# A change to a kernel

A Trainium2 kernel in Tile. Each change is traced through the code before it is run; then its result is given, and at the end why.

## The inputs

From the reference program:

~~~python
kernel_name = 'mk_metaformer_d2_conv_nhwc128_524ca1'
~~~

The reference program's inputs, by name, type and shape:

~~~text
x: float32 [4, 64, 64, 128]
L0_conv_w_qkv: float32 [128, 384]
L0_conv_w_out: float32 [128, 128]
L0_conv_b_out: float32 [128]
L0_ffn_W: float32 [128, 128]
L0_ffn_V: float32 [128, 128]
L0_ffn_gamma: float32 [128]
L0_ffn_beta: float32 [128]
L1_conv_in_proj_w: float32 [512, 128]
L1_conv_conv_w: float32 [256, 1, 3, 3]
L1_conv_conv_b: float32 [256]
L1_conv_x_proj_w: float32 [4, 40, 256]
L1_conv_dt_proj_w: float32 [4, 256, 8]
L1_conv_dt_proj_b: float32 [4, 256]
L1_conv_A_logs: float32 [1024, 16]
L1_conv_Ds: float32 [1024]
L1_conv_norm_g: float32 [256]
L1_conv_norm_b: float32 [256]
L1_conv_out_proj_w: float32 [128, 256]
L1_ffn_gate_w: float32 [64, 128]
L1_ffn_gate_b: float32 [64]
L1_ffn_weight1: float32 [64, 129, 512]
L1_ffn_weight2: float32 [64, 513, 128]
~~~

## The kernel

This version passes the check below. Parts that the changes do not touch are left out, as marked.

~~~python
from contextlib import ExitStack
import concourse.bass as bass
import concourse.tile as tile
from concourse import mybir
from concourse._compat import with_exitstack
from concourse.masks import make_identity
F32 = mybir.dt.float32
AF = mybir.ActivationFunctionType
ALU = mybir.AluOpType
AX = mybir.AxisListType
PSUM = bass.MemoryType.PSUM
DRAM = bass.MemoryType.DRAM
P = 128
B, HW, C = 4, 64, 128
L = HW * HW
CH = 512
NCH = L // CH
RPC = CH // HW
HEADS, DH = 4, 32
D, N, R, K = 256, 16, 8, 4
ND = D // P
NB, BLOCK = 4, 114
# ... lines 23 to 38 left out
    mean = ps.tile([P, CH], F32, tag="mm", name="ln_mean")
# ... lines 40 to 46 left out
    var = ps.tile([P, CH], F32, tag="mm", name="ln_var")
# ... lines 48 to 50 left out
    nc.scalar.activation(sd, var, AF.Sqrt, bias=eps)
# ... lines 52 to 54 left out
class Norms:
    def __init__(self, nc, cst, ident, channels, banks=4):
        self.nc, self.banks = nc, banks
        self.mean_of = constant(nc, cst, 1.0 / channels, "norm_mean", (P, P))
        self.mean_at = constant(nc, cst, 0.0, "norm_mean_at", (P, NCH // 4, 32))
        self.row = cst.tile([P, NCH // 4, P], F32, name="norm_row")
        for a in range(NCH // 4):
            nc.vector.memset(self.mean_at[:, a, a : a + 1], 1.0 / channels)
            for g in range(4):
                rows = slice(32 * g, 32 * g + 32)
                at = 32 * g + a
                nc.vector.tensor_copy(
                    self.row[rows, a, :], ident[rows, at : at + 1].to_broadcast([32, P])
                )
    def begin(self, ps, bufs):
        return ps.tile([P, CH], F32, tag="norm", name="norm_var", bufs=bufs)
# ... lines 71 to 74 left out
            mean = ps.tile([P, CH], F32, tag="mm", name="norm_mean_ps", bufs=self.banks)
# ... lines 76 to 91 left out
        self.nc.scalar.activation(r, var, AF.Sqrt, bias=eps)
        self.nc.vector.reciprocal(r, r)
        return r
    def scale(self, ps, r, a, centred):
        nc = self.nc
        step = 4 if self.banks > 3 else 2
        for first in range(0, 4, step):
# ... lines 99 to 101 left out
                each[g] = ps.tile([P, CH], F32, tag="mm", name="norm_each", bufs=self.banks)
# ... lines 103 to 124 left out
def attention_of_small(ctx, tc, a, x1, flag):
    nc = tc.nc
    cst = ctx.enter_context(tc.tile_pool(name="at_c", bufs=1))
    NJ = L // P
    RING = 8
    LATER = 3
    SUMMED = 8
    ident = cst.tile([P, P], F32, name="ident")
# ... lines 133 to 157 left out
    def prepare(b, ln_b, r, big, work, ps):
# ... lines 159 to 161 left out
        sums = work.tile([P, 2, NCH], F32, tag="sums", name="sums")
# ... lines 163 to 195 left out
    def attend(stream, work, ps):
        ring = work.tile([P, RING * HEADS, CH], F32, tag="ring", name="ring", bufs=1)
# ... lines 198 to 201 left out
        def scores(tag, size):
# ... lines 203 to 223 left out
            at = 0
# ... lines 225 to 252 left out
                nc.vector.tensor_add(total, chunk_state["first"], w)
# ... lines 254 to 291 left out
        turn = 0
        while ready or to_count or to_divide or to_project or later or not state["over"]:
# ... lines 294 to 297 left out
            if counting or (to_project and ending):
                slot = ps.tile([P, 3, CH], F32, tag="sb", name="sb")
                after = []
                if counting:
                    _, chunk_state, t, total = to_count.pop(0)
# ... lines 303 to 314 left out
            for tile_done in done:
                if added(*tile_done):
                    chunk_state, t, _ = tile_done
                    to_count.append((turn + LATER, chunk_state, t, chunk_state["total"]))
# ... lines 319 to 322 left out
            if to_divide and "o" in to_divide[0] and not now:
                divided(to_divide[0])
                to_project.append(to_divide.pop(0))
# ... lines 326 to 329 left out
    ):
        kept, ahead = [], centred(0, big, work, ps)
        for b in range(B):
# ... lines 333 to 335 left out
            kept.append(prepare(b, *now, big, work, ps))
        nc.vector.tensor_mul(largest[:, 2, :], largest[:, 0, :], largest[:, 1, :])
        pt = ps.tile([P, CH], F32, tag="qk", name="bound_ps")
# ... lines 339 to 341 left out
        pt = ps.tile([P, CH], F32, tag="qk", name="bound_t_ps")
# ... lines 343 to 351 left out
    ):
        def load(b):
            got = []
            for name, d in zip("qkv", kept[b]):
                t = big.tile(list(d.shape), F32, tag=name, name=f"{name}_at_{b}")
                nc.sync.dma_start(t, d)
                got.append(t)
            return got
        def stream():
            ahead = load(0)
            for b in range(B):
                q, k, v = ahead
                for c in range(NCH):
                    if c == 1 and b + 1 < B:
                        ahead = load(b + 1)
                    yield (dict(b=b, c=c, qk=(q, k), v=v),)
        attend(stream(), work, ps)
@with_exitstack
def attention_of_any(ctx, tc, a, x1):
    nc = tc.nc
    cst = ctx.enter_context(tc.tile_pool(name="at_c", bufs=1))
    big = ctx.enter_context(tc.tile_pool(name="at_b", bufs=2))
    work = ctx.enter_context(tc.tile_pool(name="at_w", bufs=2))
    dram = ctx.enter_context(tc.tile_pool(name="at_d", bufs=2, space=DRAM))
    ps = ctx.enter_context(tc.tile_pool(name="at_p", bufs=2, space=PSUM))
    ident = cst.tile([P, P], F32, name="ident")
# ... lines 378 to 385 left out
    NJ = L // P
    def load(b):
        x = big.tile([P, L], F32, tag="x", name=f"x_{b}")
        nc.sync.dma_start(x, a["x"][:, b * L : (b + 1) * L])
        ln = big.tile([P, L], F32, tag="ln", name=f"ln_{b}", bufs=1)
        for c in range(NCH):
            layer_norm(nc, ps, work, mean_of, [x[:, chunk(c)]], [ln[:, chunk(c)]], eps6)
        return x, ln
    def heads(b, p, ln):
# ... lines 395 to 399 left out
        ):
            t = big.tile([P, L], F32, tag=name, name=f"{name}_{b}_{p}")
            sums = work.tile([P, NCH], F32, tag="sums", name="sums")
            for c in range(NCH):
                pt = ps.tile([P, CH], F32, tag="mm", name="qk_ps")
# ... lines 405 to 407 left out
                nc.scalar.activation(
                    square, t[:, chunk(c)], AF.Square, accum_out=sums[:, c : c + 1]
                )
            norm = work.tile([P, 4], F32, tag="norm", name="norm")
            nc.vector.reduce_sum(norm[:, 0:1], sums, axis=AX.X)
# ... lines 413 to 416 left out
            got.append(t)
# ... lines 418 to 421 left out
    def values(b, p, ln):
        v = big.tile([P, NJ, 2, 2 * DH], F32, tag="v", name=f"v_{b}_{p}", bufs=1)
        nc.gpsimd.memset(v[:, :, :, DH:], 1.0)
        for g in range(NJ // 8):
            pt = ps.tile([P, 8, 2, DH], F32, tag="mm", name="v_ps")
# ... lines 427 to 436 left out
    def attend(b, p, x, q, k, v):
        part = work.tile([P, 2, NJ, NCH], F32, tag="part", name="part", bufs=1)
        for t in range(NJ):
            for c in range(NCH):
# ... lines 441 to 449 left out
                nc.vector.reduce_max(part[:, :, t, c], s, axis=AX.X)
        top = work.tile([P, 2, NJ], F32, tag="top", name="top")
        nc.vector.tensor_reduce(top, part, AX.X, ALU.max, negate=True)
        for i in range(2):
            pt = ps.tile([P, CH], F32, tag="mm", name="top_ps")
# ... lines 455 to 457 left out
            line = dram.tile([NJ, P], F32, tag="line", name="line")
# ... lines 459 to 463 left out
        for c in range(NCH):
            def weights(t):
# ... lines 466 to 475 left out
                nc.scalar.activation(w, s, AF.Exp)
# ... lines 477 to 498 left out
            pt = ps.tile([P, CH], F32, tag="mm", name="o_ps")
# ... lines 500 to 506 left out
    def finish(b, x):
        nc.sync.dma_start(x1[b], x)
    units = [(b, p) for b in range(B) for p in range(2)]
    x, ln = {}, {}
    x[0], ln[0] = load(0)
    ahead = heads(0, 0, ln[0])
    for n, (b, p) in enumerate(units):
        now = *ahead, values(b, p, ln[b])
        if n + 1 < len(units):
            nb, np_ = units[n + 1]
            if nb not in x:
                x[nb], ln[nb] = load(nb)
            ahead = heads(nb, np_, ln[nb])
        attend(b, p, x[b], *now)
        if p == 1:
            finish(b, x[b])
@with_exitstack
def rnn(ctx, tc, a, x1, x2):
    nc = tc.nc
    cst = ctx.enter_context(tc.tile_pool(name="rn_c", bufs=1))
    ident = cst.tile([P, P], F32, name="ident")
# ... lines 528 to 538 left out
    work = ctx.enter_context(tc.tile_pool(name="rn_w", bufs=2))
# ... lines 540 to 542 left out
    nc.scalar.activation(t[:, 0:1], mv[:, 1:2], AF.Sqrt, bias=eps5)
# ... lines 544 to 552 left out
    with tc.tile_pool(name="rn_p", bufs=2, space=PSUM) as ps:
        pt = ps.tile([P, CH], F32, tag="one", name="guess_ps", bufs=1)
# ... lines 555 to 557 left out
        for c in range(NCH):
            for b in range(B):
                nc.scalar.activation(
# ... lines 561 to 563 left out
                    bias=guess,
                )
            for sweep in range(SWEEPS):
                for b in range(B):
# ... lines 568 to 572 left out
                    if sweep + 1 < SWEEPS:
                        nc.scalar.activation(now, s, AF.Sigmoid)
                        continue
# ... lines 576 to 591 left out
        pt = ps.tile([P, CH], F32, tag="one", name="most_ps", bufs=1)
# ... lines 593 to 599 left out
def rnn_inputs(ctx, tc, a, x1, ident, eps5, z, stats):
    nc = tc.nc
    cst = ctx.enter_context(tc.tile_pool(name="ri_c", bufs=1))
    work = ctx.enter_context(tc.tile_pool(name="ri_w", bufs=2))
    ps = ctx.enter_context(tc.tile_pool(name="ri_p", bufs=2, space=PSUM))
    norms = Norms(nc, cst, ident, C)
    w_ffn = loaded(nc, cst, a["w_ffn"], "w_ffn")
    def centred(b):
        ln = work.tile([P, L], F32, tag="ln", name="ln_o")
        var = norms.begin(ps, 2)
        for n in range(NCH // 4):
            xs = []
            for c in range(4 * n, 4 * n + 4):
                x = work.tile([P, CH], F32, tag="x", name="x_wx", bufs=8)
                nc.sync.dma_start(x, x1[b][:, chunk(c)])
                xs.append([x])
# ... lines 616 to 618 left out
    for b in range(B):
# ... lines 620 to 622 left out
        for c in range(NCH):
            if c % 4 == 0:
                norms.scale(ps, r, c // 4, [[ln[:, chunk(c + g)]] for g in range(4)])
            pt = ps.tile([P, CH], F32, tag="wx", name="wx_ps")
            nc.tensor.matmul(pt, w_ffn, ln[:, chunk(c)], start=True, stop=True)
            nc.scalar.copy(z[:, b, chunk(c)], pt)
            nc.vector.bn_stats(stats[:, b * NCH + c, :], z[:, b, chunk(c)])
def one_by_one(tc, ident, vt, z, y, x1, x2):
# ... lines 631 to 634 left out
    ):
        steps = CH // B
        seq = z.rearrange("p b t -> p t b")
        done = y.rearrange("p b t -> p t b")
        for c in range(L // steps):
            pt = ps.tile([P, steps, B], F32, tag="step", name="step")
            nc.tensor.matmul(
                pt,
                ident,
                seq[:, c * steps : (c + 1) * steps, :],
# ... lines 645 to 648 left out
            for s in range(steps):
                t = c * steps + s
# ... lines 651 to 666 left out
def selective_scan(ctx, tc, a, x2, x3):
    dram = ctx.enter_context(tc.tile_pool(name="ss_d", bufs=1, space=DRAM))
    def stored(name):
        return [
            [dram.tile([P, ND, LP], F32, tag=f"{name}{b}{o}", name=f"{name}_{b}_{o}") for o in "rc"]
# ... lines 672 to 674 left out
    gates = [
        [dram.tile([P, ND, CH], F32, tag=f"z{b}{c}", name=f"z_{b}_{c}") for c in range(NCH)]
# ... lines 677 to 682 left out
def scan_inputs(ctx, tc, a, x2, us, gates):
    nc = tc.nc
    cst = ctx.enter_context(tc.tile_pool(name="si_c", bufs=1))
    big = ctx.enter_context(tc.tile_pool(name="si_b", bufs=1))
    work = ctx.enter_context(tc.tile_pool(name="si_w", bufs=2))
    ps = ctx.enter_context(tc.tile_pool(name="si_p", bufs=3, space=PSUM))
    ident = cst.tile([P, P], F32, name="ident")
# ... lines 690 to 700 left out
    for i in range(4):
        rows = slice(32 * i, 32 * i + 32)
# ... lines 703 to 708 left out
    def centred(b):
        ln = big.tile([P, L], F32, tag="ln", name=f"ln_{b}", bufs=2)
        var = norms.begin(ps, 1)
        for n in range(NCH // 4):
            xs = []
            for c in range(4 * n, 4 * n + 4):
                x = work.tile([P, CH], F32, tag="x", name="x", bufs=6)
                nc.sync.dma_start(x, x2[b][:, chunk(c)])
                xs.append([x])
            yield
            yield
            norms.centre(ps, work, var, n, xs, [[ln[:, chunk(4 * n + g)]] for g in range(4)])
            yield
            yield
        centres[b] = ln, norms.end(work, var, eps6)
    def projected(b):
        ln, r = centres[b]
        xin = xins[b] = big.tile([P, ND, L], F32, tag="xin", name=f"xin_{b}", bufs=2)
        for c in range(NCH):
            if c % 4 == 0:
                norms.scale(ps, r, c // 4, [[ln[:, chunk(c + g)]] for g in range(4)])
            z = work.tile([P, ND, CH], F32, tag="z", name="z")
            for h in range(2 * ND):
                pt = ps.tile([P, CH], F32, tag="mm", name="in_ps")
# ... lines 733 to 740 left out
            yield
    def convolved(b):
        for h in range(ND):
            u = big.tile([P, L], F32, tag="u", name=f"u_{b}", bufs=2)
            image = xins[b][:, h, :].rearrange("p (h w) -> p h w", w=HW)
            for c0 in range(0, NCH, 4):
                if b == B - 1 and c0:
                    pt = [ps.tile([P, CH], F32, tag="mm", name="conv_ps") for _ in range(3)]
                    pt.append(ps.tile([P, CH], F32, tag="norm", name="conv_ps", bufs=1))
# ... lines 750 to 752 left out
                for n, (dy, dx) in enumerate(taps):
                    left, right = max(0, -dx), min(HW, HW - dx)
                    for i in range(4):
                        first = (c0 + i) * RPC
                        top, end = max(first, -dy), min(first + RPC, HW - dy)
                        for r in range(4):
                            rows = slice(32 * r, 32 * r + 32)
                            to = pt[r][32 * i : 32 * i + 32, :].rearrange("p (h w) -> p h w", w=HW)
                            nc.tensor.matmul(
                                to[:, top - first : end - first, left:right],
# ... lines 763 to 767 left out
                for r in range(4):
                    for i in range(4):
                        rows = slice(32 * i, 32 * i + 32)
                        nc.scalar.activation(
# ... lines 772 to 774 left out
                            bias=b_conv[rows, h, r : r + 1],
                        )
                yield
# ... lines 778 to 782 left out
            for o, t in enumerate((u, by_columns)):
# ... lines 784 to 786 left out
    for _ in centred(0):
        pass
    for b in range(-1, B):
        others = [
            step(n)
            for step, n in ((projected, b + 1), (centred, b + 2))
            if n < B
        ]
        for _ in convolved(b) if b >= 0 else range(ND * NCH // 4):
            for _ in range(2):
                for other in others:
                    next(other, None)
        for other in others:
            for _ in other:
                pass
@with_exitstack
def scans(ctx, tc, a, us, ys):
    nc = tc.nc
    cst = ctx.enter_context(tc.tile_pool(name="sc_c", bufs=1))
    work = ctx.enter_context(tc.tile_pool(name="sc_w", bufs=2))
    dram = ctx.enter_context(tc.tile_pool(name="sc_d", bufs=4, space=DRAM))
    ps = ctx.enter_context(tc.tile_pool(name="sc_p", bufs=2, space=PSUM))
    T, W, NS, Q = BLOCK, NB * BLOCK, 4, N // 4
    NW = LP // W
    TILES = Q * NB
# ... lines 812 to 818 stand in the diff
    ident32 = cst.tile([P, 32], F32, name="ident32")
    fold = cst.tile([P, HALF], F32, name="fold")
    for i in range(4):
        rows = slice(32 * i, 32 * i + 32)
        nc.vector.tensor_copy(ident32[rows], ident[rows, rows])
    for i in range(2):
        rows = slice(HALF * i, HALF * i + HALF)
        nc.vector.tensor_copy(fold[rows], ident[rows, rows])
    w_x = loaded(nc, cst, a["w_x"], "w_x")
    w_dt = cst.tile([P, K, P], F32, name="w_dt")
    one = cst.tile([P, 1], F32, name="one")
    nc.vector.reduce_sum(one, ident[:, R : R + 1 + DT_ROWS[1] : DT_ROWS[1]], axis=AX.X)
    for h, row in enumerate(DT_ROWS):
        nc.sync.dma_start(w_dt[row : row + R + 1], a["w_dt"][:, :, h * P : (h + 1) * P])
    ds = loaded(nc, cst, a["ds"], "ds")
    na = loaded(nc, cst, a["a_logs"], "a_logs")
    nc.scalar.activation(na, na, AF.Exp)
    nc.vector.tensor_scalar_mul(na, na, -1.0)
    skip = cst.tile([P, ND], F32, name="skip")
    nc.vector.reduce_sum(skip, ds.rearrange("p k h -> p h k"), axis=AX.X)
    skips = cst.tile([P, ND, HALF], F32, name="skips")
    for h in range(ND):
        nc.vector.tensor_scalar_mul(skips[:, h], fold, skip[:, h : h + 1])
    decays = cst.tile([P, RINGS[0] * 2 * LANE + 1], F32, name="decays")
    nc.vector.memset(decays, 0.0)
    states = cst.tile([P, RINGS[1] * 2 * LANE], F32, name="states")
# ... lines 845 to 855 stand in the diff
        )
        return of, other.rearrange("p (i t) -> p i t", i=NB)
    class Window:
        def __init__(self, b, k, w):
            self.b, self.k, self.w = b, k, w
            self.tokens = slice(w * W, w * W + W)
            self.back = k >= 2
            self.first = w == (NW - 1 if self.back else 0)
            self.blocks = list(range(NB))[:: -1 if self.back else 1]
            self.data = slice(0, T) if self.back else slice(1, 1 + T)
            self.into = T if self.back else 0
            self.outof = 0 if self.back else T
        def order(self, ap):
# ... lines 869 to 953 stand in the diff
                .rearrange("p s (n o) -> p (s n) o", o=1)
# ... lines 955 to 1007 stand in the diff
            idle = 2 if self.block % 2 else 1
            v = self.v
            for s, quarter in enumerate(quarters):
                for h in range(ND):
                    first = 32 * ((self.block + 2 * h) % 4)
                    rows = slice(first, first + 32)
                    bank = self.db[:, SKIP + h * LANE :][:, :LANE]
                    at = v.data.start + quarter
                    b = v.b_other if h else v.b_diag
                    nc.tensor.matmul(
                        bank.rearrange("p (n t) -> p n t", n=4)[:, :, at : at + 32],
                        v.dtu[rows, h, s, :],
                        b[rows, s, 4 * self.q : 4 * self.q + 4, :],
                        start=True,
                        stop=True,
                    )
                if y is not None:
                    rows = slice(32 * idle, 32 * idle + 32)
                    nc.tensor.matmul(
                        y[:, idle // 2, :P], zeros[rows], zeros[rows], start=False, stop=False
                    )
        def edge(self, of, at):
            return of[:, : 2 * LANE].rearrange("p (h n t) -> p h n t", h=ND, t=T + 1)[:, :, :, at]
# ... lines 1031 to 1045 stand in the diff
            nc.vector.tensor_tensor_scan(
                order(self.slot(states)),
                order(self.slot(decays, 1 if self.v.back else 0)),
                order(self.db[:, SKIP:][:, : 2 * LANE]),
                0.0,
                ALU.mult,
                ALU.add,
            )
        def carry_out(self):
# ... lines 1055 to 1061 stand in the diff
            h, to = (
                self.slot(ring).rearrange("p (l n t) -> p l n t", n=4, t=T + 1)[
                    :, :, :, self.v.data
                ]
                for ring in (states, products)
            )
            nc.gpsimd.tensor_mul(to, h, c)
    summed = [None]
    def sum_of(pair, n):
        v, q = pair[0].v, pair[0].q
# ... lines 1072 to 1111 stand in the diff
        before = todo[todo.index(v) - 1]
        if v.first:
            v.carry = work.tile([P, ND, Q, 4], F32, tag="carry", name="carry")
# ... lines 1115 to 1151 stand in the diff
                for h in range(ND):
                    for r in range(2):
                        nc.sync.dma_start(
                            v.other[HALF * r : HALF * r + HALF, h, :],
# ... lines 1156 to 1185 stand in the diff
    cst = ctx.enter_context(tc.tile_pool(name="so_c", bufs=1))
    work = ctx.enter_context(tc.tile_pool(name="so_w", bufs=2))
    ps = ctx.enter_context(tc.tile_pool(name="so_p", bufs=4, space=PSUM))
    ident = cst.tile([P, P], F32, name="ident")
    make_identity(nc, ident)
    norms = Norms(nc, cst, ident, D)
    eps5 = constant(nc, cst, 1e-5, "eps5")
    norm = loaded(nc, cst, a["norm"], "norm")
    w_out = loaded(nc, cst, a["w_out"], "w_out")
    def centred(b):
        by_columns = work.tile([P, ND, L], F32, tag="yc", name=f"yc_{b}", bufs=1)
        nc.sync.dma_start(by_columns, ys[b][1][:, :, :L])
        other = by_columns.rearrange("p d (w h) -> p d h w", w=HW)
        t = work.tile([P, ND, L], F32, tag="t", name=f"ln_y_{b}")
        var = norms.begin(ps, 2)
        for n in range(NCH // 4):
            yn = []
            for c in range(4 * n, 4 * n + 4):
                y = work.tile([P, ND, CH], F32, tag="y", name="y", bufs=5)
                nc.sync.dma_start(y, ys[b][0][:, :, chunk(c)])
                for h in range(ND):
                    rows = y[:, h].rearrange("p (h w) -> p h w", w=HW)
                    nc.vector.tensor_add(rows, rows, other[:, h, c * RPC : (c + 1) * RPC, :])
                yn.append([y[:, h] for h in range(ND)])
# ... lines 1210 to 1219 left out
    for b in range(B):
# ... lines 1221 to 1223 left out
        for c in range(NCH):
            t = ln[:, :, chunk(c)]
            if c % 4 == 0:
                norms.scale(
# ... lines 1228 to 1231 left out
            for h in range(ND):
                nc.scalar.activation(
# ... lines 1234 to 1236 left out
                    scale=norm[:, 0, h : h + 1],
                    bias=norm[:, 1, h : h + 1],
# ... lines 1239 to 1250 left out
def experts(ctx, tc, a, x3, out):
    nc = tc.nc
    cst = ctx.enter_context(tc.tile_pool(name="ex_c", bufs=1))
    big = ctx.enter_context(tc.tile_pool(name="ex_b", bufs=1))
    work = ctx.enter_context(tc.tile_pool(name="ex_w", bufs=2))
    ps = ctx.enter_context(tc.tile_pool(name="ex_p", bufs=4, space=PSUM))
    dram = ctx.enter_context(tc.tile_pool(name="ex_d", bufs=1, space=DRAM))
    ident = cst.tile([P, P], F32, name="ident")
# ... lines 1259 to 1270 left out
    for pair in range(B // 2):
        lns = []
        logits = passing.tile([P, L], F32, tag="logits", name="logits")
        for i in range(2):
            b = 2 * pair + i
            x = big.tile([P, L], F32, tag=f"x{b}", name=f"x_{b}")
            nc.sync.dma_start(x, x3[b])
            xs.append(x)
            ln = passing.tile([P, L], F32, tag=f"ln{i}", name=f"ln_{b}")
            lns.append(ln)
            var = norms.begin(ps, 1)
# ... lines 1282 to 1287 left out
            rows = slice(E * i, E * i + E)
            for c in range(NCH):
                if c % 4 == 0:
                    norms.scale(ps, r, c // 4, views[c // 2 + 1])
                pt = ps.tile([P, CH], F32, tag="mm", name="gate_ps")
# ... lines 1293 to 1296 left out
        nc.scalar.activation(logits, logits, AF.Exp, bias=t[:, 0:1], accum_out=t[:, 1:2])
# ... lines 1298 to 1301 left out
        kept = big.tile([P, L], F32, tag=f"kept{pair}", name=f"kept_{pair}")
        nc.vector.match_replace(kept, top, logits, 0.0)
        nc.vector.tensor_sub(kept, logits, kept)
        chosen.append(kept)
        accs = [ps.tile([P, E], F32, tag="acc", name="pool_ps", bufs=2) for _ in range(2)]
        for g in range(L // CH):
# ... lines 1308 to 1312 left out
            for i in range(2):
                pl = ps.tile([P, 4, P], F32, tag="mm", name="ln_t_ps")
# ... lines 1315 to 1317 left out
                nc.scalar.copy(sl, pl)
# ... lines 1319 to 1327 left out
        for i in range(2):
            nc.vector.tensor_copy(pooled[:, :, 2 * pair + i], accs[i])
    G, AHEAD = 4, 6
# ... lines 1331 to 1334 left out
    def load(n):
        if n >= 2 * SETS:
            return
        s, layer = order_of_use[n]
        w = fetched.tile([P, G, HID], F32, tag="weights", name="weights")
        nc.sync.dma_start(w, a[f"w{layer + 1}"][:, G * s : G * s + G, :])
        weights[layer * SETS + s] = w
# ... lines 1342 to 1344 left out
    for n in range(AHEAD):
        load(n)
    outs = cst.tile([P, SETS, C], F32, name="outs")
    hidden = {}
    def first_layer(s):
        pt = ps.tile([P, HID], F32, tag="mm", name="h_ps")
# ... lines 1351 to 1361 left out
    def turned(s, h):
        pt = ps.tile([P, NHC, G, 32], F32, tag="mm", name="h_t_ps")
        for n in range(NHC):
            nc.tensor.transpose(
                pt[:, n].rearrange("p g b -> p (g b)"), h[:, n : HID : NHC], ident
            )
        t = work.tile([P, NHC, G, 32], F32, tag="hidden", name="hidden", bufs=3)
        bias = b1[:, :, G * s : G * s + G].rearrange("p n (g o) -> p n g o", o=1)
        nc.vector.tensor_add(t, pt, bias.to_broadcast([P, NHC, G, 32]))
        nc.scalar.activation(t, t, AF.Gelu)
        hidden[s] = t
    def second_layer(s):
        pt = ps.tile([P, C], F32, tag="mw", name="e_ps", bufs=1)
# ... lines 1375 to 1384 left out
        nc.scalar.copy(outs[:, s, :], pt)
    hs = {}
    for s in range(SETS + 2):
        if s < SETS:
            load(2 * s + AHEAD)
            load(2 * s + 1 + AHEAD)
            hs[s] = first_layer(s)
        if 0 <= s - 1 < SETS:
            turned(s - 1, hs.pop(s - 1))
# ... lines 1394 to 1398 left out
    for pair in range(B // 2):
        t = work.tile([P, C], F32, tag="by_expert", name="by_expert")
        for i in range(2):
            for g in range(G):
                row = 32 * g + 2 * pair + i
                nc.sync.dma_start(t[E * i + g : E * i + E : G, :], turned_outs[row])
        nc.vector.tensor_add(t, t, b2)
        by_expert.append(t)
    for pair in range(B // 2):
        for c in range(NCH):
            pos = []
            for i in range(2):
                rows = slice(E * i, E * i + E)
                po = ps.tile([P, CH], F32, tag="mm", name="scatter_ps")
                nc.tensor.matmul(
                    po, by_expert[pair][rows], chosen[pair][rows, chunk(c)], start=True, stop=True
                )
                pos.append(po)
            for i in range(2):
                b = 2 * pair + i
# ... lines 1419 to 1421 left out
def model(tc, a, out):
    with tc.tile_pool(name="between", bufs=1, space=DRAM) as pool:
        def images(name):
            return [
                pool.tile([P, L], F32, tag=f"{name}{b}", name=f"{name}_{b}") for b in range(B)
# ... lines 1427 to 1432 left out
def laid_out(i):
# ... lines 1434 to 1437 left out
    def each_head(w):
        pair = heads_of(w)
        out = np.zeros((C, 2, 2, P), w.dtype)
        out[:, :, 0, : P // 2] = pair[:, :, : P // 2]
        out[:, :, 1, P // 2 :] = pair[:, :, P // 2 :]
        return out
    def apart(w):
        out = np.zeros((K, P, D), w.dtype)
        out[:, 32 : 32 + N], out[:, 64 : 64 + N] = w[:, R : R + N], w[:, R + N :]
# ... lines 1447 to 1449 left out
    def turned(w):
        return w.reshape(*w.shape[:-1], 2, 2, P // 2).swapaxes(-3, -2).reshape(*w.shape)
# ... lines 1452 to 1455 left out
    arrays = {
        "x": i["x"].reshape(B * L, C).T,
# ... lines 1458 to 1465 left out
        "w_ffn": i["L0_ffn_W"].T,
        "v_ffn": i["L0_ffn_V"].T,
        "bn": np.stack([i["L0_ffn_gamma"], i["L0_ffn_beta"]], axis=1),
        "w_in": np.concatenate([ip[:D].T, turned(ip[D:].T)], axis=1),
        "w_conv": cw.reshape(ND, P, 9).transpose(1, 0, 2),
        "b_conv": i["L1_conv_conv_b"].reshape(ND, P).T,
        "w_x": apart(i["L1_conv_x_proj_w"]).reshape(K, P, ND, P).transpose(3, 2, 0, 1),
        "w_dt": np.concatenate(
            [i["L1_conv_dt_proj_w"].transpose(2, 0, 1), i["L1_conv_dt_proj_b"][None]], axis=0
        ),
        "a_logs": i["L1_conv_A_logs"].reshape(K, ND, P, N).transpose(2, 0, 1, 3),
        "ds": i["L1_conv_Ds"].reshape(K, ND, P).transpose(2, 0, 1),
        "norm": turned(np.stack([i["L1_conv_norm_g"], i["L1_conv_norm_b"]]))
        .reshape(2, ND, P)
        .transpose(2, 0, 1),
        "w_out": turned(i["L1_conv_out_proj_w"]).reshape(C, ND, P).transpose(2, 1, 0),
        "w_gate": i["L1_ffn_gate_w"].T,
# ... lines 1483 to 1489 left out
def kernel(**inputs):
# ... lines 1491 to 1504 left out
    return np.ascontiguousarray(got.T).reshape(B, HW, HW, C)
~~~

## The check

Each version is built for the chip and then run in the instruction-level simulator with its race detector on. The run must end, and the outputs must be finite and agree with the reference within bounds. A version can fail by a data race, a semaphore race, a deadlock, NaN or inf, wrong values, a read of memory that it has not written, or a refusal by the build. The simulator fills memory that was never written with NaN and refuses most reads of bytes that still belong to an earlier tile. Tile gives a tile its slot at its first write; tiles of one tag take their slots in the order in which the code first writes them, while other ready work may be reordered; a deadlock over slots is found when the kernel is built.

## Change 1, to the kernel above

~~~diff
--- before.py
+++ after.py
@@ -812,7 +812,7 @@
     HALF = P // 2
     LANE = 4 * (T + 1)
     RINGS = 12, 4, 12
-    C_RING = 3
+    C_RING = 9
     SKIP = CH - LANE
     ident = cst.tile([P, P], F32, name="ident")
     make_identity(nc, ident)
@@ -845,11 +845,15 @@
     products = cst.tile([P, RINGS[2] * 2 * LANE], F32, name="products")
     slots = {id(ring): n for ring, n in zip((decays, states, products), RINGS)}
     zeros = constant(nc, cst, 0.0, "zeros", (P, P))
-    c_ring = cst.tile([P, C_RING * NB * 4 * T], F32, name="c_ring")
-    def lane_of(ring, p, lane):
-        return (2 * (p % slots[id(ring)]) + lane) * LANE
+    c_ring = cst.tile([P, C_RING * 4 * T], F32, name="c_ring")
+    mm = ps.tile([P, ND, CH], F32, tag="mm", name="mm", bufs=1)
+    def slot_of(ring, t):
+        n = slots[id(ring)]
+        if n % (3 * NB) == 0:
+            return (t.pair[0].g % (n // NB) * NB + t.nth) * 2 * LANE
+        return t.p % n * 2 * LANE
     def window_of(ring, rows, g, n, at, other):
-        places = [lane_of(ring, g.start + i, g.h) for i in g.v.blocks]
+        places = [slot_of(ring, g.tiles[g.v.blocks.index(i)]) + g.h * LANE for i in range(NB)]
         first = ring[rows, places[0] + n * (T + 1) + at :]
         of = bass.AP(
             ring.tensor, first.offset, [first.ap[0], [places[1] - places[0], NB], [1, T]]
@@ -869,85 +873,70 @@
             return backwards(ap) if self.back else ap
     quarters = [0, 32, 64, T - 32]
     def split(of, to):
-        of = of.rearrange("p (i t) -> p i t", i=NB)
+        of = of.rearrange("p (i t) -> p i t", t=T)
         return (
             (of[:, :, :96].rearrange("p i (s t) -> p s i t", t=32), to[:, :3]),
             (of[:, :, T - 32 :], to[:, 3]),
         )
     def project(v):
         k = v.k
-        yield 1
+        yield -BEFORE
         v.u = work.tile([P, ND, W], F32, tag="u", name="u", bufs=3)
         nc.sync.dma_start(v.u, us[v.b][k % 2][:, :, v.tokens])
-        yield 2
-        x_ps = ps.tile([P, CH], F32, tag="mm0", name="x_ps", bufs=1)
-        for h in range(ND):
+        x_ps = mm[:, 0]
+        for h, turn in enumerate((-33, -31)):
+            yield turn
             nc.tensor.matmul(
                 x_ps[:, :W], w_x[:, h, k, :], v.u[:, h, :], start=h == 0, stop=h == ND - 1
             )
-            yield 1
-        xd = work.tile([P, W], F32, tag="xd", name="xd", bufs=1)
+        yield -30
+        xd = work.tile([P, W], F32, tag="xd", name="xd", bufs=2)
         nc.scalar.activation(xd, x_ps[:, :W], AF.Identity, bias=one)
         v.c_rows = dram.tile([NB, N, T], F32, tag="c", name="c_rows")
         nc.sync.dma_start(
             v.c_rows.rearrange("i n t -> n i t"),
             xd[64 : 64 + N].rearrange("n (i t) -> n i t", i=NB),
         )
-        yield 3
+        yield -29
         b_rows = work.tile([32 + N, NS, NB, 32], F32, tag="b_rows", name="b_rows", bufs=1)
         for of, to in split(xd[32 : 32 + N], b_rows[32:]):
             nc.scalar.copy(to, of)
-        yield 3
-        pts = []
+        yield -27
+        pts = mm[:, :, :W]
         for h, row in enumerate(DT_ROWS):
             rows = slice(row, row + R + 1)
-            pt = ps.tile([P, CH], F32, tag=f"mm{h}", name="dt_ps", bufs=1)[:, :W]
-            nc.tensor.matmul(pt, w_dt[rows, k, :], xd[rows], start=True, stop=True)
-            pts.append(pt)
-        yield 1
-        e_dtu = work.tile([P, ND * NS * P], F32, tag="e", name="e_dtu", bufs=1)
-        e = e_dtu[:, : ND * W].rearrange("p (h t) -> p h t", h=ND)
-        v.dt = work.tile([P, ND, W], F32, tag="dt", name="dt")
-        for to, func in ((e, AF.Abs), (v.dt, AF.Relu)):
-            for h in range(ND):
-                nc.scalar.activation(to[:, h], pts[h], func)
-            yield 1
+            nc.tensor.matmul(pts[:, h], w_dt[rows, k, :], xd[rows], start=True, stop=True)
+        yield -26
+        e = work.tile([P, ND, W], F32, tag="e", name="e", bufs=1)
+        nc.scalar.activation(e, pts, AF.Abs)
+        yield -25
+        v.dt = work.tile([P, ND, W], F32, tag="dt", name="dt", bufs=3)
+        nc.scalar.activation(v.dt, pts, AF.Relu)
+        yield -24
         if v is todo[0]:
             nc.scalar.preload_act_table_set("natural_log_exp_and_others")
         nc.scalar.activation(e, e, AF.Exp, scale=-1.0)
-        yield 1
-        log = work.tile([P, ND, W], F32, tag="log", name="log", bufs=1)
+        yield -22
+        log_dtu = work.tile([P, ND * NS * P], F32, tag="log", name="log_dtu", bufs=1)
+        log = log_dtu[:, : ND * W].rearrange("p (h t) -> p h t", h=ND)
         nc.scalar.activation(log, e, AF.Copy, scale=-0.5, bias=1.0)
-        yield 1
-        for h in range(ND):
-            nc.scalar.activation(pts[h], e[:, h], AF.Ln, bias=1.0)
-        for h in range(ND):
-            nc.gpsimd.tensor_mul(log[:, h], log[:, h], e[:, h])
-            yield 1
-        for h in range(ND):
-            nc.vector.tensor_max(log[:, h], pts[h], log[:, h])
-            yield 1
-            nc.gpsimd.tensor_add(v.dt[:, h], v.dt[:, h], log[:, h])
-        yield 1
-        dtu = e_dtu.rearrange("p (h s i t) -> p h s i t", h=ND, s=NS, i=NB)
-        v.dtu = work.tile([P, ND, NS, P], F32, tag="dtu_t", name="dtu_t")
+        yield -21
+        nc.scalar.activation(pts, e, AF.Ln, bias=1.0)
+        nc.gpsimd.tensor_mul(log, log, e)
+        for h, turn in enumerate((-19, -18)):
+            yield turn
+            nc.vector.tensor_max(log[:, h], pts[:, h], log[:, h])
+        yield -17
+        nc.gpsimd.tensor_add(v.dt, v.dt, log)
+        yield -15
+        b_ps = mm[:, 1, : NS * N].rearrange("p (s n) -> p s n", s=NS)
+        for i in range(NS):
+            part = b_rows[32 : 32 + N, i].rearrange("n i t -> n (i t)")
+            nc.tensor.transpose(b_ps[:, i, :], part, ident[32 : 32 + N, 32 : 32 + N])
+        yield -14
         v.b_diag = work.tile([P, NS, N, 32], F32, tag="b_diag", name="b_diag")
-        b_ps = ps.tile([P, NS, N], F32, tag="mm0", name="b_ps", bufs=1)
-        def times_u(h):
-            for (dt, to), (u, _) in zip(split(v.dt[:, h], dtu[:, h]), split(v.u[:, h], dtu[:, h])):
-                nc.gpsimd.tensor_mul(to, dt, u)
-        def turned(h):
-            pt = ps.tile([P, NS, P], F32, tag="mm1", name="dtu_ps", bufs=1)
-            for i in range(NS):
-                part = dtu[:, h, i].rearrange("p i t -> p (i t)")
-                if h == 0:
-                    nc.tensor.transpose(pt[:, i, :], part, ident)
-                    continue
-                for r in range(2):
-                    to, of = (slice(HALF * x, HALF * x + HALF) for x in (r, 1 - r))
-                    nc.tensor.matmul(pt[to, i, :], part[:, of], ident, start=True, stop=True)
-            return pt
-        def diagonals(i):
+        for i, turn in ((0, -14), (2, -13)):
+            yield turn
             nc.vector.tensor_mul(
                 v.b_diag[:, i : i + 2].rearrange("p s n t -> p (s n) t"),
                 b_ps[:, i : i + 2]
@@ -955,53 +944,54 @@
                 .to_broadcast([P, 2 * N, 32]),
                 ident32.rearrange("p (o t) -> p o t", o=1).to_broadcast([P, 2 * N, 32]),
             )
-        times_u(0)
-        yield 1
-        times_u(1)
-        for i in range(NS):
-            part = b_rows[32 : 32 + N, i].rearrange("n i t -> n (i t)")
-            nc.tensor.transpose(b_ps[:, i, :], part, ident[32 : 32 + N, 32 : 32 + N])
-        yield 1
-        pt = turned(0)
-        diagonals(0)
-        yield 1
-        nc.scalar.copy(v.dtu[:, 0], pt)
-        yield 1
-        pt = turned(1)
-        diagonals(2)
-        yield 1
-        nc.scalar.copy(v.dtu[:, 1], pt)
+        yield -12
         v.b_other = work.tile([P, NS, N, 32], F32, tag="b_other", name="b_other")
         for r in range(2):
             to, of = (slice(HALF * x, HALF * x + HALF) for x in (r, 1 - r))
             nc.sync.dma_start(v.b_other[to], v.b_diag[of])
+        dtu = log_dtu.rearrange("p (s x t) -> p s x t", s=NS, t=32)
+        dt, u = (of.rearrange("p h t -> p (h t)") for of in (v.dt, v.u))
+        for (x, to), (y, _) in zip(split(dt, dtu), split(u, dtu)):
+            nc.gpsimd.tensor_mul(to, x, y)
+        yield -7
+        v.dtu = work.tile([P, ND, NS, P], F32, tag="dtu_t", name="dtu_t")
+        turned = mm.rearrange("p h (s d) -> p h s d", s=NS)
+        for i in range(NS):
+            halves = dtu[:, i].rearrange("p x t -> p (x t)")
+            nc.tensor.transpose(turned[:, 0, i, :], halves[:, :P], ident)
+        for i in range(NS):
+            halves = dtu[:, i].rearrange("p x t -> p (x t)")
+            for r in range(2):
+                to, of = (slice(HALF * x, HALF * x + HALF) for x in (r, 1 - r))
+                nc.tensor.matmul(
+                    turned[to, 1, i, :], halves[:, P:][:, of], ident, start=True, stop=True
+                )
+        yield -5
+        nc.scalar.copy(v.dtu, turned)
     class Group:
-        def __init__(self, v, h, q, start, nth):
-            self.v, self.h, self.q, self.start = v, h, q, start
-            self.c_at = nth % C_RING * NB * 4 * T
-        def load(self):
-            if self.h:
-                return
+        def __init__(self, v, h, q, g):
+            self.v, self.h, self.q, self.g = v, h, q, g
+            self.start = NB * g + g % 2
+            self.tiles = []
+        def decay(self, n):
             v = self.v
-            to = c_ring[:, self.c_at : self.c_at + NB * 4 * T]
-            nc.sync.dma_start(
-                to.rearrange("p (i t) -> p i t", i=NB),
-                v.c_rows[:, 4 * self.q : 4 * self.q + 4, :]
-                .rearrange("(o i) n t -> o i (n t)", o=1)
-                .to_broadcast([P, NB, 4 * T]),
-            )
-        def decay(self, which):
-            v = self.v
-            for n in which:
-                at = 4 * self.q + n
-                scale = na[:, v.k, self.h, at : at + 1]
-                to, dt = window_of(decays, slice(0, P), self, n, 1, v.dt[:, self.h])
-                nc.scalar.activation(to, dt, AF.Exp, scale=scale)
+            at = 4 * self.q + n
+            scale = na[:, v.k, self.h, at : at + 1]
+            to, dt = window_of(decays, slice(0, P), self, n, 1, v.dt[:, self.h])
+            nc.scalar.activation(to, dt, AF.Exp, scale=scale)
     class Tile:
         def __init__(self, p, pair, nth):
             self.p, self.pair, self.nth = p, pair, nth
             self.v, self.q = pair[0].v, pair[0].q
             self.block = self.v.blocks[nth]
+            self.c_at = p % C_RING * 4 * T
+        def load(self):
+            nc.sync.dma_start(
+                c_ring[:, self.c_at : self.c_at + 4 * T],
+                self.v.c_rows[self.block, 4 * self.q : 4 * self.q + 4, :]
+                .rearrange("(o n) t -> o (n t)", o=1)
+                .to_broadcast([P, 4 * T]),
+            )
         def fill(self):
             self.db = ps.tile([P, 2 * CH], F32, tag="db", name="db")
             y = summed[-1]
@@ -1031,15 +1021,14 @@
         def carry(self):
             return self.v.carry[:, :, self.q, :]
         def slot(self, ring, shift=0):
-            at = lane_of(ring, self.p, 0) + shift
+            at = slot_of(ring, self) + shift
             return ring[:, at : at + 2 * LANE]
-        def carry_in(self, before):
-            v = self.v
+        def carry_in(self):
             if not self.nth:
-                begin(v)
-            nc.vector.tensor_copy(
-                self.edge(self.db[:, SKIP:], v.into),
-                self.edge(before.slot(states), v.outof) if self.nth else self.carry(),
+                begin(self.v)
+            nc.scalar.copy(
+                self.edge(self.db[:, SKIP:], self.v.into),
+                self.edge(at[self.p - 2].slot(states), self.v.outof) if self.nth else self.carry(),
             )
         def scan(self):
             order = self.v.order
@@ -1055,7 +1044,7 @@
             if self.nth == NB - 1:
                 nc.scalar.copy(self.carry(), self.edge(self.slot(states), self.v.outof))
         def times_c(self):
-            first = c_ring[:, self.pair[0].c_at + self.block * 4 * T :]
+            first = c_ring[:, self.c_at :]
             c = bass.AP(
                 c_ring.tensor, first.offset, [first.ap[0], [0, ND], [T, 4], [1, T]]
             )
@@ -1072,40 +1061,47 @@
         if q == 0 and n == 0:
             v.y = ps.tile([P, 2, CH], F32, tag="y", name="y", bufs=1)
             summed.append(v.y)
-        if q == 0 and n == 0 and (v.k == 0 or v.k >= 2):
-            for r in range(2):
-                rows = slice(HALF * r, HALF * r + HALF)
-                for h in range(ND):
-                    nc.tensor.matmul(
-                        v.y[HALF * h : HALF * h + HALF, r, :W],
-                        ident[rows, rows] if v.k else skips[rows, h, :],
-                        (v.other if v.k else v.u)[rows, h, :],
-                        start=True,
-                        stop=False,
-                    )
         for r in range(2):
             rows = slice(HALF * r, HALF * r + HALF)
             for h, g in enumerate(pair):
                 y = v.y[HALF * h : HALF * h + HALF, r, :W]
-                begins = q == 0 and n == 0 and v.k == 1
+                begins = q == 0 and n == 0
                 ends = q == Q - 1 and n == 3
                 of, to = window_of(products, rows, g, n, v.data.start, y)
                 nc.tensor.matmul(to, ident[rows, rows], of, start=begins, stop=ends)
         if n == 3:
             summed.append(v.y if q < Q - 1 else None)
+    def add_other(v):
+        if v.k == 1:
+            return
+        for r in range(2):
+            rows = slice(HALF * r, HALF * r + HALF)
+            for h in range(ND):
+                nc.tensor.matmul(
+                    v.y[HALF * h : HALF * h + HALF, r, :W],
+                    ident[rows, rows] if v.k else skips[rows, h, :],
+                    (v.other if v.k else v.u)[rows, h, :],
+                    start=False,
+                    stop=False,
+                )
     def finish(v):
         v.sum = work.tile([P, ND, W], F32, tag="sum", name="sum")
         nc.scalar.copy(v.sum, v.y[:, :, :W])
         nc.sync.dma_start(ys[v.b][v.k % 2][:, :, v.tokens], v.sum)
-    todo, tiles = [], []
+    todo, pairs, at = [], [], {}
     for b in range(B):
         for k in range(K):
             for w in list(range(NW))[:: -1 if k >= 2 else 1]:
                 v = Window(b, k, w)
                 todo.append(v)
                 for q in range(Q):
-                    pair = [Group(v, h, q, len(tiles), len(tiles) // NB) for h in range(ND)]
-                    tiles += [Tile(len(tiles) + nth, pair, nth) for nth in range(NB)]
+                    pair = [Group(v, h, q, len(pairs)) for h in range(ND)]
+                    pairs.append(pair)
+                    for nth in range(NB):
+                        t = Tile(pair[0].start + 2 * nth, pair, nth)
+                        at[t.p] = t
+                        for g in pair:
+                            g.tiles.append(t)
     def begin(v):
         if hasattr(v, "carry"):
             return
@@ -1115,37 +1111,39 @@
             nc.vector.memset(v.carry, 0.0)
         else:
             v.carry = before.carry
+    BEFORE = 35
     with tc.manual_schedule():
-        BEFORE = 35
         running = []
-        made = {v: False for v in todo}
-        def forward(v):
-            wait = next(v.steps, None)
-            if wait is None:
-                made[v] = True
-            return wait or 0
-        def start(v):
-            v.steps = project(v)
-            v.wait = forward(v)
-            running.append(v)
-        def projections():
+        def projections(p):
+            nth, turn = divmod(p + BEFORE, TILES)
+            if turn == 0 and nth < len(todo):
+                v = todo[nth]
+                v.steps, v.starts = project(v), nth * TILES
+                v.goes_on = next(v.steps)
+                running.append(v)
             for v in list(running):
-                v.wait -= 1
-                if v.wait <= 0:
-                    v.wait = forward(v)
-                if made[v]:
+                while v.goes_on is not None and p - v.starts >= v.goes_on:
+                    v.goes_on = next(v.steps, None)
+                if v.goes_on is None:
                     running.remove(v)
         def decay(p):
-            p += 6
-            if p not in range(len(tiles)):
-                return
-            step = p % NB
-            pair = tiles[p - step].pair
-            if step == 0:
-                pair[0].load()
-            pair[step // 2].decay((0, 1) if step % 2 == 0 else (2, 3))
+            for g, turns in exponentials.get(p % (2 * NB), ()):
+                g += p // (2 * NB) * 2
+                if g in range(len(pairs)):
+                    for n in turns:
+                        pairs[g][n // 4].decay(n % 4)
+        exponentials = {
+            4: [(2, (0, 1, 2))],
+            5: [(2, (3, 4, 5))],
+            6: [(2, (6, 7))],
+            7: [(3, (0, 1))],
+            0: [(1, (2, 3))],
+            1: [(1, (4, 5))],
+            2: [(1, (6,))],
+            3: [(1, (7,))],
+        }
         def before(p):
-            v = todo[(p + 4) // TILES] if (p + 4) % TILES == 0 and p + 4 in range(len(tiles)) else None
+            v = todo[(p + 4) // TILES] if (p + 4) % TILES == 0 and (p + 4) // TILES in range(len(todo)) else None
             if v is not None and v.back:
                 v.other = work.tile([P, ND, W], F32, tag="sum", name="other")
                 of = ys[v.b][v.k % 2][:, :, v.tokens]
@@ -1156,30 +1154,34 @@
                             of[HALF * h : HALF * h + HALF, r, :],
                         )
         def sums(p):
-            p -= 6
-            if p in range(len(tiles)):
-                sum_of(tiles[p].pair, p % NB)
+            g, turn = divmod(p - 10, NB)
+            for g, n in ((g, 0), (g, 1)) if turn == 0 else ((g, 2), (g, 3)) if turn == 2 else ():
+                if g in range(len(pairs)):
+                    sum_of(pairs[g], n)
+            w, turn = divmod(p - 13, TILES)
+            if turn == 0 and w in range(len(todo)):
+                add_other(todo[w])
         def finished(p):
-            p -= 6 + TILES
-            if p >= 0 and p % TILES == 0:
-                finish(tiles[p].v)
-        for p in range(-BEFORE, len(tiles) + 7):
+            w, turn = divmod(p - 25, TILES)
+            if turn == 0 and w in range(len(todo)):
+                finish(todo[w])
+        for p in range(-BEFORE, max(at) + 12):
             finished(p)
-            if p + 1 in range(len(tiles)):
-                tiles[p + 1].fill()
-            if p in range(len(tiles)):
-                tiles[p].scan()
-            if p + 1 in range(len(tiles)):
-                tiles[p + 1].carry_in(tiles[p] if p >= 0 else None)
-            if p in range(len(tiles)):
-                tiles[p].carry_out()
-                tiles[p].times_c()
+            if p + 1 in at:
+                at[p + 1].fill()
+                at[p + 1].carry_in()
+            if p - 1 in at:
+                at[p - 1].carry_out()
+            if p in at:
+                at[p].scan()
+            sums(p)
+            if p in at:
+                at[p].times_c()
+            if p + 6 in at:
+                at[p + 6].load()
             before(p)
-            sums(p)
             decay(p)
-            if (turn := p + BEFORE) % TILES == 0 and turn // TILES < len(todo):
-                start(todo[turn // TILES])
-            projections()
+            projections(p)
 @with_exitstack
 def scan_outputs(ctx, tc, a, x2, ys, gates, x3):
     nc = tc.nc
~~~

### Trace

1. Hunks in order.
- `C_RING` goes from 3 to 9.
- `c_ring` becomes nine slots of 4·T. A persistent PSUM tile `mm` [P,2,512] (2 banks) replaces tags mm0/mm1. `slot_of` replaces `lane_of`.
- `project` becomes a generator of absolute turns. `xd` gets bufs 2, `dt` bufs 3, and `e` and `log_dtu` swap sizes.
- `Group`/`Tile` get new indices (`start = NB * g + g % 2`, tiles at `start + 2*nth`). C loads become one per tile.
- `carry_in` moves to ScalarE and reads `at[self.p - 2]`.
- `sum_of` starts y itself, and `add_other` comes later.
- The schedule loop is rewritten.

2. Constants: T=114, W=456, LANE=460, Q=4, TILES=16. Group 0 has p=0,2,4,6; group 1 has 5,7,9,11; group 2 has 8,10,12,14; group 3 has 13,15,17,19. Evens and odds interleave without a duplicate key, and p=1 and p=3 are absent. Every use is guarded by `in at`, and `at[self.p - 2]` is used only when `nth` is nonzero, so it exists.

3. PSUM space: db is 2 banks × 2 bufs, y 2, mm 2, so 8 banks. SBUF: `c_ring` goes from 5472 to 4104 floats (−5472 B), `xd` +1824 B, `dt` +3648 B, `e` −448 B, `log_dtu` +448 B. The sum is 0, so space is as before.

4. Do two projections clash in `mm`? Window n at turn t meets window n−1 at t+16.
- x_ps (bank 0) at −33/−31 meets −17/−15. The older window last read `pts` at −18, and its `b_ps` transposes at −15 are in bank 1, so the open x_ps sum in bank 0 keeps its bits.
- dt matmuls at −27 meet −11, after the `b_ps` reads at −14/−13.
- The older window's `turned` at −7 meets −23, after Relu at −25.
- Ln writes `pts` at −21, meeting the older copy at −5. `running` holds the older window first, so `nc.scalar.copy(v.dtu, turned)` precedes it.

In each bank, each phase ends before the next begins. Each change of row tile in a bank has a reader between.

5. SBUF tiles of `project`.
- `b_rows` (1 buf) is written at −29, meeting −13, after the transposes at −15.
- `e`: −26 meets −10, last read at −21.
- `log_dtu`: −22 meets −6, last read at −7.
- `u` (3 bufs) is reloaded by window n+3 at p=16n+13; `add_other` reads it at 16n+13, and `sums(p)` stands before `projections(p)`.
- `b_diag` (2 bufs): the new write at 16n+18 follows `fill()` of tile 16n+19 in the same iteration.
- `dtu_t`: 16n+27 against a last use at 16n+18.
- `dt`: 16n+23 against the last exponential at 16n+11.

6. Are the shapes right? `split` of 912 columns gives 8×114, and `dtu` is [P,4,8,32] with x = h·4+i. `[:, :, :96]` maps to [P,3,8,32], and the tail to [P,8,32]. All 1024 columns are written. `halves[:, :P]` is h=0. `halves[:, P:][:, of]` with swapped `to` keeps the half swap that `fill` expects in `(self.block + 2 * h) % 4`. For `xd[32:48]`, i is 4 as before. The GpSimd operands are all SBUF; `tensor_max` has one PSUM input.

7. Decays. Slots are `(g % 3 * 4 + nth) * 920`, so the stride between blocks is ±920 and `window_of`'s two-place step holds; for backward windows `blocks.index(i)` gives 3−i. Exponentials: g=0 at p=−4,−3,−2 (n 0–7) before scan 0; g=1 at −1,0,1,2,3 before scan 5; g=2 at 4,5,6 before 8; g=3 at 7..11 before 13. Reuse: even g has its last scan at 4g+6, with g+3 written from 4g+7; odd g at 4g+7, with 4g+8. Column 0 of each lane keeps the memset zero, and the +1 shift ends at the spare last column.

8. States use p%4. Scan p is read by `times_c` at p, by `carry_out` at iteration p+1, and by the carry of p+2 at iteration p+1; the overwrite comes at p+4. For tile 7 (g=1), iteration 6 fills and copies the edge from states of tile 5, scanned at iteration 5. The db slot of tile p+1 last served p−1, scanned an iteration earlier. Carries of q come from group g−4, finished eight or more turns before.

9. Products and y. The last `times_c` is at 4g+6 or 4g+7; sums run at 4g+10 and 4g+12. Group g+3 writes from 4g+12 (even) or 4g+13 (odd), and `sums(p)` precedes `times_c`. y starts at 16w+10 with n=0, one start per bank and half, each covering all 456 columns. `add_other` at 16w+13 accumulates, the last sum is at 16w+24, and `finish` is at 16w+25; the next y begins at 16w+26. The zero matmuls in `fill` see None until the first sum and after the last. The PSUM page's rule that the first start clears the bank × quadrant bits fits, since no second start falls in an open group.

10. C ring: the load of tile p+6 replaces p−3, whose product was issued three turns earlier. `c_rows` of window w, in DRAM, has its last load at 16w+13.

11. Tag `sum` (2 bufs) now holds `other(w)` from 16w−4 to 16w+13, while `other(w+1)` is first written at 16w+12. Does that block? `sum(w-1)` was written and sent out at 16w+9, so all its accessors are earlier and its slot can be released. Slots come from a free pool at first write, so only `other(w)` is still held. A strictly rotating allocator would want `other(w)`'s slot; this is the one thin place. The ys data read for `other` was finished at least eight windows earlier.

12. Loop end: max(at)=4g+7 for the last g, and the range runs to 4g+18; `finish` is at 4g+13, so it is reached. The names `at`, `pairs`, `BEFORE`, `add_other` are bound before their calls.

13. Weighing: no certain fault was found. The riskiest new access is the time-shared `mm`, closed by the older-first `for v in list(running)` with the turns of step 4. Second is the `sum` tag. The forecast is a pass.

Verdict before the run: it passes the check (chance of passing: 78 in 100).

### Result

The version passed the check. It also gave the right result on a Trainium2 chip.

## Why change 1 passed

A near version deadlocked:

~~~text
DeadlockException: Deadlock detected!
Tile e_dtu_53691 (needed by I-53692, InstActivation from kernel.py::912) is waiting for a slot of tag 'e' of pool 'sc_w' (bufs=1); all of that tag's slots are held by e_dtu_53653.
If the tiles on a line above must be live at the same time, raise bufs= for their tag or give some of them another tag.
  line 1502, in kernel: with tile.TileContext(nc) as tc:
~~~

From that version to this one:

~~~diff
--- before.py
+++ after.py
@@ -908,6 +908,5 @@
             nc.tensor.matmul(pts[:, h], w_dt[rows, k, :], xd[rows], start=True, stop=True)
         yield -26
-        e_dtu = work.tile([P, ND * NS * P], F32, tag="e", name="e_dtu", bufs=1)
-        e = e_dtu[:, : ND * W].rearrange("p (h t) -> p h t", h=ND)
+        e = work.tile([P, ND, W], F32, tag="e", name="e", bufs=1)
         nc.scalar.activation(e, pts, AF.Abs)
         yield -25
@@ -919,5 +918,6 @@
         nc.scalar.activation(e, e, AF.Exp, scale=-1.0)
         yield -22
-        log = work.tile([P, ND, W], F32, tag="log", name="log", bufs=1)
+        log_dtu = work.tile([P, ND * NS * P], F32, tag="log", name="log_dtu", bufs=1)
+        log = log_dtu[:, : ND * W].rearrange("p (h t) -> p h t", h=ND)
         nc.scalar.activation(log, e, AF.Copy, scale=-0.5, bias=1.0)
         yield -21
@@ -934,4 +934,5 @@
             part = b_rows[32 : 32 + N, i].rearrange("n i t -> n (i t)")
             nc.tensor.transpose(b_ps[:, i, :], part, ident[32 : 32 + N, 32 : 32 + N])
+        yield -14
         v.b_diag = work.tile([P, NS, N, 32], F32, tag="b_diag", name="b_diag")
         for i, turn in ((0, -14), (2, -13)):
@@ -949,5 +950,5 @@
             to, of = (slice(HALF * x, HALF * x + HALF) for x in (r, 1 - r))
             nc.sync.dma_start(v.b_other[to], v.b_diag[of])
-        dtu = e_dtu.rearrange("p (s x t) -> p s x t", s=NS, t=32)
+        dtu = log_dtu.rearrange("p (s x t) -> p s x t", s=NS, t=32)
         dt, u = (of.rearrange("p h t -> p (h t)") for of in (v.dt, v.u))
         for (x, to), (y, _) in zip(split(dt, dtu), split(u, dtu)):
~~~

The easiest place to break was the one-buffer scratch in `project`. Windows start 16 turns apart, so a `bufs=1` tile must have its last use in the order written before the next window first writes that tag, unless that use can go ahead of the new write.

In this version `e` is written at turn -26 and last read at -21. The next window's write falls at the older window's -10. `log_dtu` lives from -22 to -7, and the next write falls at -6, one turn after the transposes read `dtu`. The line that keeps this is `dtu = log_dtu.rearrange("p (s x t) -> p s x t", s=NS, t=32)`.

The near version built `dtu` on `e_dtu`, which then lived from -26 to -7, 19 turns against a spacing of 16. The next window's `nc.scalar.activation(e, pts, AF.Abs)` came at the older -10, ahead of the older transposes at -7. That older tile could not be released before the new write, and the older transposes could not go ahead of it, since they overwrite the columns of `mm` that the activation reads as `pts`.

The message names that activation, the new `e_dtu_53691` and the holder `e_dtu_53653`. The pair is likely windows 0 and 1: window 1's activation falls at p = -10, before the first `fill`, `load` or `decay`, so only projection steps lie between ids so close.

The rule comes from the code's turns and the message's slot report.

The trace in hindsight. Step 5 decided it: "-22 meets -6, last read at -7" and "-26 meets -10, last read at -21" are the lifetimes that this version keeps, and the second is the one that the near version breaks, by stretching tag `e` to -7. Step 13 nevertheless ranked `mm` and tag `sum` as the risks.

Step 8 is false in "The db slot of tile p+1 last served p−1": p=1 and p=3 do not exist, so with two buffers taken in turn tile 4 follows tile 0 and tile 5 follows tile 2. Those are earlier tiles, so the safety holds.

The pass settles step 11 in that `other(w+1)` did get a slot. That fits a free pool, but it rules out strict rotation only if the read of `other(w)` at 16w+13 was not moved ahead of the write at 16w+12, which the pass does not show. The window counts rested on left-out `LP`, and the dt rows on left-out `DT_ROWS`.

To carry over. When a generator's stages are pinned to fixed turns and one-buffer scratch is reused for a later product, compare each tile's span from first write to last read with the spacing between windows.
